# Split-precision first layer (high/low fp32r parts of Z and W_top1), a single one-hot buffer, and a reworked step program

A Trainium2 kernel in raw Bass, reviewed for correctness before it was run.

## The reference

~~~python
import numpy as np
import jax
import jax.numpy as jnp
def _softmax(x, axis=-1):
    return jax.nn.softmax(x, axis=axis)
def _gelu(x):
    return jax.nn.gelu(x, approximate=True)
def _silu(x):
    return jax.nn.silu(x)
def _sigmoid(x):
    return jax.nn.sigmoid(x)
def _layernorm(x, axis=-1, eps=1e-05):
    m = jnp.mean(x, axis=axis, keepdims=True)
    v = jnp.var(x, axis=axis, keepdims=True)
    return (x - m) / jnp.sqrt(v + eps)
def _scatter_add(tgt, idx, src, axis=0):
    return tgt.at[idx].add(src)
def _segment_sum(src, seg, n):
    return jax.ops.segment_sum(src, seg, n)
kernel_name = 'mk_dlrm_tower_d1_rec_r8_c0b0ef'
def setup_inputs(seed: int=0):
    np.random.seed(seed)
    _w = jnp.asarray
    def _rec_inputs():
        import jax
        import jax.numpy as jnp
        _tk = jax.random.key(seed)
        ids = jnp.stack([jax.random.randint(jax.random.fold_in(_tk, 200 + f), (512,), 0, v, jnp.int32) for f, v in enumerate([1000, 1000, 12500, 1250, 12500, 125000, 1250, 1000, 12500, 12500, 1000, 12500, 12500, 12500, 1250, 1250, 12500, 12500, 1000, 1000, 1000, 1000, 1000, 1000, 1000, 1000])], axis=1)
        tbl_0 = 0.05 * jax.random.normal(jax.random.fold_in(_tk, 500 + 0), (1000, 128), jnp.float32)
        tbl_1 = 0.05 * jax.random.normal(jax.random.fold_in(_tk, 500 + 1), (1000, 128), jnp.float32)
        tbl_2 = 0.05 * jax.random.normal(jax.random.fold_in(_tk, 500 + 2), (12500, 128), jnp.float32)
        tbl_3 = 0.05 * jax.random.normal(jax.random.fold_in(_tk, 500 + 3), (1250, 128), jnp.float32)
        tbl_4 = 0.05 * jax.random.normal(jax.random.fold_in(_tk, 500 + 4), (12500, 128), jnp.float32)
        tbl_5 = 0.05 * jax.random.normal(jax.random.fold_in(_tk, 500 + 5), (125000, 128), jnp.float32)
        tbl_6 = 0.05 * jax.random.normal(jax.random.fold_in(_tk, 500 + 6), (1250, 128), jnp.float32)
        tbl_7 = 0.05 * jax.random.normal(jax.random.fold_in(_tk, 500 + 7), (1000, 128), jnp.float32)
        tbl_8 = 0.05 * jax.random.normal(jax.random.fold_in(_tk, 500 + 8), (12500, 128), jnp.float32)
        tbl_9 = 0.05 * jax.random.normal(jax.random.fold_in(_tk, 500 + 9), (12500, 128), jnp.float32)
        tbl_10 = 0.05 * jax.random.normal(jax.random.fold_in(_tk, 500 + 10), (1000, 128), jnp.float32)
        tbl_11 = 0.05 * jax.random.normal(jax.random.fold_in(_tk, 500 + 11), (12500, 128), jnp.float32)
        tbl_12 = 0.05 * jax.random.normal(jax.random.fold_in(_tk, 500 + 12), (12500, 128), jnp.float32)
        tbl_13 = 0.05 * jax.random.normal(jax.random.fold_in(_tk, 500 + 13), (12500, 128), jnp.float32)
        tbl_14 = 0.05 * jax.random.normal(jax.random.fold_in(_tk, 500 + 14), (1250, 128), jnp.float32)
        tbl_15 = 0.05 * jax.random.normal(jax.random.fold_in(_tk, 500 + 15), (1250, 128), jnp.float32)
        tbl_16 = 0.05 * jax.random.normal(jax.random.fold_in(_tk, 500 + 16), (12500, 128), jnp.float32)
        tbl_17 = 0.05 * jax.random.normal(jax.random.fold_in(_tk, 500 + 17), (12500, 128), jnp.float32)
        tbl_18 = 0.05 * jax.random.normal(jax.random.fold_in(_tk, 500 + 18), (1000, 128), jnp.float32)
        tbl_19 = 0.05 * jax.random.normal(jax.random.fold_in(_tk, 500 + 19), (1000, 128), jnp.float32)
        tbl_20 = 0.05 * jax.random.normal(jax.random.fold_in(_tk, 500 + 20), (1000, 128), jnp.float32)
        tbl_21 = 0.05 * jax.random.normal(jax.random.fold_in(_tk, 500 + 21), (1000, 128), jnp.float32)
        tbl_22 = 0.05 * jax.random.normal(jax.random.fold_in(_tk, 500 + 22), (1000, 128), jnp.float32)
        tbl_23 = 0.05 * jax.random.normal(jax.random.fold_in(_tk, 500 + 23), (1000, 128), jnp.float32)
        tbl_24 = 0.05 * jax.random.normal(jax.random.fold_in(_tk, 500 + 24), (1000, 128), jnp.float32)
        tbl_25 = 0.05 * jax.random.normal(jax.random.fold_in(_tk, 500 + 25), (1000, 128), jnp.float32)
        _rk = jax.random.fold_in(_tk, 7)
        r_dense_proj = -0.000520686 + 1.00062 * jax.random.normal(jax.random.fold_in(_rk, 101), (512, 128), jnp.float32)
        W_top1 = 0.0405887 * jax.random.normal(jax.random.fold_in(_tk, 801), (607, 512), jnp.float32)
        W_top2 = 0.0441942 * jax.random.normal(jax.random.fold_in(_tk, 802), (512, 256), jnp.float32)
        W_top3 = 0.0625 * jax.random.normal(jax.random.fold_in(_tk, 803), (256, 1), jnp.float32)
        b_top1 = jnp.zeros((512,), jnp.float32)
        b_top2 = jnp.zeros((256,), jnp.float32)
        return (r_dense_proj, ids, tbl_0, tbl_1, tbl_2, tbl_3, tbl_4, tbl_5, tbl_6, tbl_7, tbl_8, tbl_9, tbl_10, tbl_11, tbl_12, tbl_13, tbl_14, tbl_15, tbl_16, tbl_17, tbl_18, tbl_19, tbl_20, tbl_21, tbl_22, tbl_23, tbl_24, tbl_25, W_top1, b_top1, W_top2, b_top2, W_top3)
    r_dense_proj, ids, tbl_0, tbl_1, tbl_2, tbl_3, tbl_4, tbl_5, tbl_6, tbl_7, tbl_8, tbl_9, tbl_10, tbl_11, tbl_12, tbl_13, tbl_14, tbl_15, tbl_16, tbl_17, tbl_18, tbl_19, tbl_20, tbl_21, tbl_22, tbl_23, tbl_24, tbl_25, W_top1, b_top1, W_top2, b_top2, W_top3 = _rec_inputs()
    def _L0_rec_setup():
        import jax, jax.numpy as jnp
        import numpy as np
        key = jax.random.key(seed)
        k1, k2 = jax.random.split(key)
        B, N_SPARSE, D = (2048, 26, 128)
        dense_proj = jax.random.normal(k1, (B, D), dtype=jnp.float32)
        sparse_embs = jax.random.normal(k2, (B, N_SPARSE, D), dtype=jnp.float32)
        return {'dense_proj': dense_proj, 'sparse_embs': sparse_embs}
    _L0_rec_all = _L0_rec_setup()
    _L0_rec_in = {k: v for k, v in _L0_rec_all.items() if k in ()}
    del _L0_rec_all
    return {'r_dense_proj': r_dense_proj, 'ids': ids, 'tbl_0': tbl_0, 'tbl_1': tbl_1, 'tbl_2': tbl_2, 'tbl_3': tbl_3, 'tbl_4': tbl_4, 'tbl_5': tbl_5, 'tbl_6': tbl_6, 'tbl_7': tbl_7, 'tbl_8': tbl_8, 'tbl_9': tbl_9, 'tbl_10': tbl_10, 'tbl_11': tbl_11, 'tbl_12': tbl_12, 'tbl_13': tbl_13, 'tbl_14': tbl_14, 'tbl_15': tbl_15, 'tbl_16': tbl_16, 'tbl_17': tbl_17, 'tbl_18': tbl_18, 'tbl_19': tbl_19, 'tbl_20': tbl_20, 'tbl_21': tbl_21, 'tbl_22': tbl_22, 'tbl_23': tbl_23, 'tbl_24': tbl_24, 'tbl_25': tbl_25, 'W_top1': W_top1, 'b_top1': b_top1, 'W_top2': W_top2, 'b_top2': b_top2, 'W_top3': W_top3}
def reference(r_dense_proj, ids, tbl_0, tbl_1, tbl_2, tbl_3, tbl_4, tbl_5, tbl_6, tbl_7, tbl_8, tbl_9, tbl_10, tbl_11, tbl_12, tbl_13, tbl_14, tbl_15, tbl_16, tbl_17, tbl_18, tbl_19, tbl_20, tbl_21, tbl_22, tbl_23, tbl_24, tbl_25, W_top1, b_top1, W_top2, b_top2, W_top3):
    import jax
    import jax.numpy as jnp
    def _L0_rec_ref(dense_proj, sparse_embs):
        import jax, jax.numpy as jnp
        import numpy as np
        all_vecs = jnp.concatenate([dense_proj[:, None, :], sparse_embs], axis=1)
        n = all_vecs.shape[1]
        interactions = jnp.einsum('bnd,bmd->bnm', all_vecs, all_vecs)
        rows, cols = np.triu_indices(n, k=1)
        interact_flat = interactions[:, rows, cols]
        return jnp.concatenate([dense_proj, interact_flat], axis=1)
    e = jnp.stack([tbl_0[ids[:, 0]], tbl_1[ids[:, 1]], tbl_2[ids[:, 2]], tbl_3[ids[:, 3]], tbl_4[ids[:, 4]], tbl_5[ids[:, 5]], tbl_6[ids[:, 6]], tbl_7[ids[:, 7]], tbl_8[ids[:, 8]], tbl_9[ids[:, 9]], tbl_10[ids[:, 10]], tbl_11[ids[:, 11]], tbl_12[ids[:, 12]], tbl_13[ids[:, 13]], tbl_14[ids[:, 14]], tbl_15[ids[:, 15]], tbl_16[ids[:, 16]], tbl_17[ids[:, 17]], tbl_18[ids[:, 18]], tbl_19[ids[:, 19]], tbl_20[ids[:, 20]], tbl_21[ids[:, 21]], tbl_22[ids[:, 22]], tbl_23[ids[:, 23]], tbl_24[ids[:, 24]], tbl_25[ids[:, 25]]], axis=1)
    z = _L0_rec_ref(r_dense_proj, e)
    z = z.reshape(z.shape[0], -1)
    h = jnp.concatenate([z, r_dense_proj], axis=1)
    h = jnp.maximum(h @ W_top1 + b_top1, 0.0)
    h = jnp.maximum(h @ W_top2 + b_top2, 0.0)
    y = h @ W_top3
    return y
_drawn_inputs = setup_inputs
def setup_inputs(seed=0):
    import zlib
    import numpy as np
    out = dict(_drawn_inputs(seed))
    spreads = {'b_top1': (0.0, 0.1), 'b_top2': (0.0, 0.1)}
    factors = {}
    for name, (base, spread) in spreads.items():
        noise = np.random.default_rng([zlib.crc32(name.encode()), seed]).standard_normal(out[name].shape)
        drawn = base * np.exp(spread * noise) if base else spread * noise
        out[name] = jnp.asarray(drawn.astype(out[name].dtype))
    for name, factor in factors.items():
        out[name] = (out[name] * factor).astype(out[name].dtype)
    return out
~~~

## The kernel before

This version passed the check below.

~~~python
import concourse.bass as bass
from concourse import mybir
from contextlib import ExitStack
P = 128
BATCH, D = 512, 128
NTAB = 26
NVEC = NTAB + 1
SLOTS = 32
H1, H2 = 512, 256
TILES = BATCH // P
QUADS = 4
NCOL = NVEC - 1
GROUPS = P // QUADS
GB = 8
NGB = GROUPS // GB
MH = (NCOL + 3) // 4
ONES_ROW = 96
KT = MH + 2
CH = 8
ONEHOT = [(0, 0), (1, 0), (7, 0), (10, 0), (18, 1), (19, 1), (20, 1)]
F32 = mybir.dt.float32
F32R = mybir.dt.float32r
I32 = mybir.dt.int32
ALU = mybir.AluOpType
ACT = mybir.ActivationFunctionType
_HOT = [f for f, _ in ONEHOT]
SLOT_VEC = [0] + [1 + f for f in range(NTAB) if f not in _HOT] + [1 + f for f in reversed(_HOT)]
SLOT_OF = {v - 1: s for s, v in enumerate(SLOT_VEC) if v}
def turns(t):
    n = NVEC - sum(t >= first for _, first in ONEHOT)
    return [range(b, min(b + 4, n)) for b in range(0, n, 4)]
def program():
    always = [i for i, (_, first) in enumerate(ONEHOT) if first == 0]
    later = [i for i, (_, first) in enumerate(ONEHOT) if first > 0]
    steps, rows0 = [("split", 0), ("split", 1)], list(range(len(turns(0))))
    for i in always:
        steps += [("onehot", i)]
        if i + 2 in always:
            steps += [("split", i + 2)]
        if rows0:
            steps += [("rows", 0, rows0.pop(0))]
    steps += [("rows", 0, b) for b in rows0]
    splits = later[:2]
    for t in range(TILES):
        after = t + 1 < TILES
        banks = list(range(len(turns(t + 1)))) if after else []
        half = len(banks) // 2
        steps += [("hidden", t - 1)] * (t > 0) + [("gram", t, 0)]
        if t == 0:
            steps += [("split", i) for i in splits]
        steps += [("second", t - 1)] * (t > 0) + [("gram", t, 1)]
        for k in (2, 3):
            if t == 0 and later:
                i = later.pop(0)
                steps += [("onehot", i)] + [("split", i + 2)] * (i + 2 < len(ONEHOT))
            steps += [("gram", t, k)]
        steps += [("rows", t + 1, b) for b in banks[:half]] + [("first", t), ("relu", t)]
        while t == 0 and later:
            steps += [("onehot", later.pop(0))]
        steps += [("rows", t + 1, b) for b in banks[half:]]
    return steps + [("hidden", TILES - 1), ("second", TILES - 1)]
PROGRAM = program()
EVENTS = [s for s in PROGRAM if s[0] in ("onehot", "rows", "hidden")]
FIRST_GRAM = EVENTS.index([s for s in PROGRAM[:PROGRAM.index(("gram", 0, 0))] if s in EVENTS][-1]) + 1
EMPTIER = ["act" if n < FIRST_GRAM or n % 2 else "dve" for n in range(len(EVENTS))]
def emptied(n):
    return EMPTIER[n], EMPTIER[:n + 1].count(EMPTIER[n])
def fills(t):
    return [n for n, s in enumerate(EVENTS)
            if s[0] == "rows" and s[1] == t or s[0] == "onehot" and ONEHOT[s[1]][1] <= t]
def pulls(quads):
    return [(j, mq, len(range(mq, NCOL, 4))) for j in quads for mq in range(4)]
def dlrm_tower(nc, dense, ids, hot_ids, hot_tables, tables, w1, w2, b2, w3, out):
    ctx = ExitStack()
    with ctx:
        def sb(name, shape, dtype=F32):
            return ctx.enter_context(nc.sbuf_tensor(name, shape, dtype))
        def pb(name, shape):
            return ctx.enter_context(nc.psum_tensor(name, shape, F32))
        def sem(name):
            return ctx.enter_context(nc.semaphore(name))
        idx = sb("idx", [P, TILES, NTAB], I32)
        ident = sb("ident", [P, P])
        vecs = sb("vecs", [P, 2, len(turns(0)) * 4, D])
        XT = sb("XT", [P, TILES, P, SLOTS])
        Z = sb("Z", [P, MH, P])
        row_i = sb("row_i", [P, CH], I32)
        row = sb("row", [P, CH])
        hot_id = sb("hot_id", [P, 2, BATCH], I32)
        raw = sb("raw", [P, 2, CH, D])
        high = sb("high", [P, 2, CH, D], F32R)
        low = sb("low", [P, 2, CH, D], F32R)
        hot = sb("hot", [P, 2, CH, BATCH], F32R)
        w1_sb = sb("w1_sb", [P, KT, H1])
        w2_sb = sb("w2_sb", [P, H1 // P, H2])
        b2_sb = sb("b2_sb", [P, H2])
        w3_sb = sb("w3_sb", [P, H2])
        h1 = sb("h1", [P, H1])
        h1T = sb("h1T", [P, H1 // P, P])
        h2 = sb("h2", [P, H2])
        h2r = sb("h2r", [P, H2])
        y = sb("y", [P, TILES])
        turn_ps = [pb(f"turn_ps{i}", [P, 4, P]) for i in range(2)]
        gram_ps = [pb(f"gram_ps{i}", [P, GB, P]) for i in range(2)]
        h1_ps = pb("h1_ps", [P, H1])
        h2_ps = pb("h2_ps", [P, 2 * H2])
        ids_in = sem("ids_in")
        dense_in = [sem(f"dense_in{t}") for t in range(TILES)]
        hot_id_in = [sem(f"hot_id_in{i}") for i in range(2)]
        raw_in = [sem(f"raw_in{i}") for i in range(2)]
        w1_in = sem("w1_in")
        w2_in = sem("w2_in")
        rows_in = sem("rows_in")
        gathered = [[sem(f"gathered{t}_{b}") for b in range(len(turns(t)))] for t in range(TILES)]
        ident_set = sem("ident_set")
        pads_set = sem("pads_set")
        row_set = sem("row_set")
        w1_added = sem("w1_added")
        high_set = sem("high_set")
        hot_set = sem("hot_set")
        turned = sem("turned")
        taken = {"act": sem("taken_act"), "dve": sem("taken_dve")}
        grams = sem("grams")
        pulled_dve = sem("pulled_dve")
        pulled_act = sem("pulled_act")
        h1_summed = sem("h1_summed")
        h1_ready = sem("h1_ready")
        h2_summed = sem("h2_summed")
        h2_biased = sem("h2_biased")
        h2_relued = sem("h2_relued")
        y_ready = sem("y_ready")
        y_stored = sem("y_stored")
        block = ctx.enter_context(nc.Block())
        @block.sync
        def _(sp):
            def load_hot(i):
                if i >= 2:
                    sp.wait_ge(hot_set, (CH + 1) * (i - 1))
                sp.dma_start(hot_id[:, i % 2, :], hot_ids[i, :].partition_broadcast(P)).then_inc(hot_id_in[i % 2], 16)
                sp.dma_start(raw[:, i % 2, :, :], hot_tables[i]).then_inc(raw_in[i % 2], 16)
            def load_dense(t):
                if t >= 2:
                    sp.wait_ge(turned, EVENTS.index(("rows", t - 2, 0)) + 1)
                sp.dma_start(vecs[:, t % 2, 0, :], dense[t * P:(t + 1) * P, :]).then_inc(dense_in[t], 16)
            sp.dma_start(idx[:], ids).then_inc(ids_in, 16)
            load_hot(0)
            load_dense(0)
            load_hot(1)
            load_dense(1)
            load_hot(2)
            load_hot(3)
            sp.dma_start(w1_sb[:], w1).then_inc(w1_in, 16)
            sp.dma_start(w2_sb[:], w2).then_inc(w2_in, 16)
            sp.dma_start(b2_sb[:], b2.partition_broadcast(P)).then_inc(rows_in, 16)
            sp.dma_start(w3_sb[:], w3.partition_broadcast(P)).then_inc(rows_in, 16)
            for i in range(4, len(ONEHOT)):
                load_hot(i)
            for t in range(2, TILES):
                load_dense(t)
            for t in range(TILES):
                sp.wait_ge(y_ready, t + 1)
                sp.dma_start(out[t * P:(t + 1) * P, :], y[:, t:t + 1]).then_inc(y_stored, 16)
            sp.wait_ge(y_stored, 16 * TILES)
        @block.gpsimd
        def _(pool):
            pool.iota(row_i[:], pattern=[[1, CH]], base=0, channel_multiplier=CH).then_inc(row_set, 1)
            pool.memset(ident[:], 0.0).then_inc(ident_set, 1)
            pool.wait_ge(ident_set, 1)
            pool.affine_select(out=ident[:], in_=ident[:], compare_op=ALU.not_equal, fill=1.0,
                               base=0, pattern=[[-1, P]], channel_multiplier=1).then_inc(ident_set, 1)
            pool.wait_ge(ids_in, 16)
            for t in range(TILES):
                for b, slots in enumerate(turns(t)):
                    if t >= 2:
                        pool.wait_ge(turned, EVENTS.index(("rows", t - 2, b)) + 1)
                    for slot in slots:
                        if slot >= 1:
                            f = SLOT_VEC[slot] - 1
                            pool.indirect_dma_start(
                                vecs[:, t % 2, slot, :], None, tables[f],
                                bass.IndirectOffsetOnAxis(ap=idx[:, t, f:f + 1], axis=0),
                            ).then_inc(gathered[t][b], 16)
        def empty(eng, name, copy, n):
            if EMPTIER[n] != name:
                return
            kind, bank = EVENTS[n][0], turn_ps[n % 2]
            eng.wait_ge(turned, n + 1)
            if kind == "onehot":
                table, first = ONEHOT[EVENTS[n][1]]
                ins = copy(XT[:, first:, :, SLOT_OF[table]],
                           bank[:, first:, :])
            elif kind == "rows":
                t, b = EVENTS[n][1:]
                slots = turns(t)[b]
                ins = copy(XT[:, t, :, slots[0]:slots[-1] + 1],
                           bank[:, 0:len(slots), :].rearrange("p f b -> p b f"))
            else:
                ins = copy(h1T[:], bank[:])
            ins.then_inc(taken[name], 1)
        def pull(eng, copy, quads, t, k, done):
            eng.wait_ge(grams, NGB * t + k + 1)
            for j, mq, n in pulls(quads):
                last = copy(
                    Z[32 * mq:32 * mq + 32, 0:n, 4 * GB * k + j:4 * GB * (k + 1):4].rearrange("p m g -> p g m"),
                    gram_ps[k % 2][32 * j:32 * j + 32, :, NCOL * j + mq:NCOL * (j + 1):4])
            last.then_inc(done, 1)
        @block.vector
        def _(dve):
            copy = nc.vector.tensor_copy
            dve.memset(XT[:, :, :, NVEC:SLOTS], 0.0).then_inc(pads_set, 1)
            dve.memset(Z[64:128, MH - 1, :], 0.0).then_inc(pads_set, 1)
            dve.wait_ge(pads_set, 2)
            dve.memset(Z[ONES_ROW:ONES_ROW + 1, MH - 1, :], 1.0).then_inc(pads_set, 1)
            dve.wait_ge(row_set, 1)
            copy(row[:], row_i[:]).then_inc(row_set, 1)
            dve.wait_ge(row_set, 2)
            def split(i):
                slot, first = i % 2, ONEHOT[i][1]
                dve.wait_ge(high_set, i + 1)
                if i >= 2:
                    dve.wait_ge(turned, EVENTS.index(("onehot", i - 2)) + 1)
                dve.tensor_tensor(low[:, slot], raw[:, slot], high[:, slot].bitcast(F32),
                                  ALU.subtract).then_inc(hot_set, 1)
                dve.wait_ge(hot_id_in[slot], 16 * (i // 2 + 1))
                for c in range(CH):
                    dve.tensor_scalar(hot[:, slot, c, first * P:], hot_id[:, slot, first * P:], row[:, c:c + 1], None,
                                      ALU.is_equal).then_inc(hot_set, 1)
            def last_layer(t):
                dve.wait_ge(h2_summed, t + 1)
                dve.tensor_tensor(h2[:], h2_ps[:, 0:H2], b2_sb[:], ALU.add).then_inc(h2_biased, 1)
                dve.wait_ge(h2_biased, t + 1)
                dve.tensor_scalar(h2r[:], h2[:], 0.0, None, ALU.max).then_inc(h2_relued, 1)
                dve.wait_ge(h2_relued, t + 1)
                dve.tensor_tensor_reduce(h2[:], h2r[:], w3_sb[:], 1.0, 0.0, ALU.mult, ALU.add,
                                         y[:, t:t + 1]).then_inc(y_ready, 1)
            for step in PROGRAM:
                kind, at = step[0], step[1:]
                if kind == "split":
                    split(*at)
                if kind == "gram":
                    pull(dve, copy, (0, 1), *at, pulled_dve)
                if step == ("gram", 0, 1):
                    dve.wait_ge(w1_in, 16)
                    dve.tensor_tensor(w1_sb[:, MH, :], w1_sb[:, MH, :], w1_sb[:, MH + 1, :],
                                      ALU.add).then_inc(w1_added, 1)
                    dve.wait_ge(rows_in, 32)
                if step in EVENTS:
                    empty(dve, "dve", copy, EVENTS.index(step))
                if kind == "second":
                    last_layer(*at)
        @block.scalar
        def _(act):
            def copy(o, i):
                return nc.scalar.activation(o, i, ACT.Copy)
            for step in PROGRAM:
                kind, at = step[0], step[1:]
                if kind == "split":
                    i = at[0]
                    act.wait_ge(raw_in[i % 2], 16 * (i // 2 + 1))
                    if i >= 2:
                        act.wait_ge(turned, EVENTS.index(("onehot", i - 2)) + 1)
                    copy(high[:, i % 2], raw[:, i % 2]).then_inc(high_set, 1)
                if step == ("gram", 0, 0):
                    act.wait_ge(pads_set, 3)
                if kind == "gram":
                    pull(act, copy, (2, 3), *at, pulled_act)
                if kind == "relu":
                    act.wait_ge(h1_summed, at[0] + 1)
                    nc.scalar.activation(h1[:], h1_ps[:], ACT.Relu).then_inc(h1_ready, 1)
                if step in EVENTS:
                    empty(act, "act", copy, EVENTS.index(step))
        @block.tensor
        def _(pe):
            def taken_out(n):
                name, count = emptied(n)
                pe.wait_ge(taken[name], count)
            def event(step):
                n = EVENTS.index(step)
                if n >= 2:
                    taken_out(n - 2)
                return turn_ps[n % 2]
            def onehot(i):
                bank, slot, first = event(("onehot", i)), i % 2, ONEHOT[i][1]
                for c in range(CH):
                    pe.wait_ge(hot_set, (CH + 1) * i + c + 2)
                    for part in (high, low):
                        mm = nc.tensor.matmul(bank[:, first:, :].rearrange("p t b -> p (t b)"), part[:, slot, c, :], hot[:, slot, c, first * P:],
                                              start=c == 0 and part is high, stop=c == CH - 1 and part is low)
                mm.then_inc(turned, 1)
            def rows(t, b):
                bank, slots = event(("rows", t, b)), turns(t)[b]
                if b == 0:
                    pe.wait_ge(dense_in[t], 16)
                pe.wait_ge(gathered[t][b], 16 * len([s for s in slots if s >= 1]))
                for i, slot in enumerate(slots):
                    mm = nc.tensor.transpose(bank[:, i, :], vecs[:, t % 2, slot, :], ident[:])
                mm.then_inc(turned, 1)
            def gram(t, k):
                if k == 0:
                    for name in taken:
                        counts = [emptied(n)[1] for n in fills(t) if EMPTIER[n] == name]
                        if counts:
                            pe.wait_ge(taken[name], max(counts))
                if t == k == 0:
                    pe.wait_ge(pads_set, 3)
                if NGB * t + k >= 2:
                    pe.wait_ge(pulled_dve, NGB * t + k - 1)
                    pe.wait_ge(pulled_act, NGB * t + k - 1)
                for g in range(GB):
                    s = QUADS * (GB * k + g)
                    mm = nc.tensor.matmul(gram_ps[k % 2][:, g, 0:QUADS * NCOL],
                                          XT[:, t, s:s + QUADS, :].rearrange("p b s -> p (b s)"),
                                          XT[:, t, s:s + QUADS, 1:NVEC], start=True, stop=True)
                mm.then_inc(grams, 1)
            def first(t):
                if t == 0:
                    pe.wait_ge(w1_added, 1)
                else:
                    pe.wait_ge(h1_ready, t)
                nc.tensor.matmul(h1_ps[:], XT[:, t, :, 0], w1_sb[:, MH, :], start=True, stop=False)
                pe.wait_ge(pulled_dve, NGB * (t + 1))
                pe.wait_ge(pulled_act, NGB * (t + 1))
                for mh in range(MH):
                    mm = nc.tensor.matmul(h1_ps[:], Z[:, mh, :], w1_sb[:, mh, :], start=False, stop=mh == MH - 1)
                mm.then_inc(h1_summed, 1)
            def hidden(t):
                bank = event(("hidden", t))
                pe.wait_ge(h1_ready, t + 1)
                for c in range(H1 // P):
                    mm = nc.tensor.transpose(bank[:, c, :], h1[:, c * P:(c + 1) * P], ident[:])
                mm.then_inc(turned, 1)
            def second(t):
                if t == 0:
                    pe.wait_ge(w2_in, 16)
                else:
                    pe.wait_ge(h2_biased, t)
                taken_out(EVENTS.index(("hidden", t)))
                for c in range(H1 // P):
                    mm = nc.tensor.matmul(h2_ps[:, 0:H2], h1T[:, c, :], w2_sb[:, c, :],
                                          start=c == 0, stop=c == H1 // P - 1)
                mm.then_inc(h2_summed, 1)
            pe.wait_ge(ident_set, 2)
            parts = {"onehot": onehot, "rows": rows, "gram": gram, "first": first, "hidden": hidden, "second": second}
            for step in PROGRAM:
                if step[0] in parts:
                    parts[step[0]](*step[1:])
def w1_rows():
    import numpy as np
    pairs = NVEC * (NVEC - 1) // 2
    bias, zero = D + pairs + D, D + pairs + D + 1
    rows = np.full((P, KT), zero)
    for n in range(NVEC):
        for m in range(n + 1, NVEC):
            mh, mq = divmod(m - 1, 4)
            a, b = sorted((SLOT_VEC[n], SLOT_VEC[m]))
            rows[32 * mq + n, mh] = D + a * (2 * NVEC - a - 1) // 2 + b - a - 1
    rows[ONES_ROW, MH - 1] = bias
    rows[:, MH] = np.arange(D)
    rows[:, MH + 1] = D + pairs + np.arange(D)
    return rows
def kernel(**inputs):
    import numpy as np
    import concourse.bacc as bacc
    from concourse.bass_utils import run_bass_kernel_spmd as run
    inputs = {k: np.asarray(v) for k, v in inputs.items()}
    w1 = np.concatenate([inputs["W_top1"], inputs["b_top1"][None, :], np.zeros((1, H1), np.float32)])[w1_rows()]
    hot = np.stack([np.pad(inputs[f"tbl_{f}"], ((0, P * CH - inputs[f"tbl_{f}"].shape[0]), (0, 0))) for f, _ in ONEHOT])
    arrays = {
        "dense": inputs["r_dense_proj"],
        "ids": inputs["ids"].reshape(TILES, P, NTAB).transpose(1, 0, 2),
        "hot_ids": inputs["ids"][:, [f for f, _ in ONEHOT]].T,
        "hot_tables": hot.reshape(len(ONEHOT), P, CH, D),
        "w1": w1,
        "w2": inputs["W_top2"].reshape(H1 // P, P, H2).transpose(1, 0, 2),
        "b2": inputs["b_top2"],
        "w3": inputs["W_top3"][:, 0],
    }
    arrays |= {f"tbl_{f}": inputs[f"tbl_{f}"] for f in range(NTAB)}
    arrays = {k: np.ascontiguousarray(v) for k, v in arrays.items()}
    nc = bacc.Bacc("TRN2", target_bir_lowering=False, num_devices=1)
    ap = {k: nc.dram_tensor(k, v.shape, mybir.dt.from_np(v.dtype), kind="ExternalInput").ap()
          for k, v in arrays.items()}
    out = nc.dram_tensor("y_out", (BATCH, 1), F32, kind="ExternalOutput").ap()
    dlrm_tower(nc, ap["dense"], ap["ids"], ap["hot_ids"], ap["hot_tables"], [ap[f"tbl_{f}"] for f in range(NTAB)],
               ap["w1"], ap["w2"], ap["b2"], ap["w3"], out)
    return run(nc, [arrays], core_ids=[0]).results[0]["y_out"]
~~~

## The change

The first top-MLP layer moves from plain fp32 matmuls to three fp32r products per weight block: high×high, high×low and low×high. ScalarE writes the rounded high part of Z and of `W_top1`, and VectorE subtracts to get the low part, chunk by chunk behind the Gram pulls. `W_top1` is streamed in five pieces through a two-deep raw buffer and split as it arrives. To make room, the one-hot matrix is kept once, with a per-chunk release semaphore, and the one-hot list shrinks from seven tables to five.

~~~diff
--- before.py
+++ after.py
@@ -14,11 +14,12 @@
 GB = 8
 NGB = GROUPS // GB
 MH = (NCOL + 3) // 4
 ONES_ROW = 96
-KT = MH + 2
+ZT = MH + 1
+W1P = (ZT + 2) // 2
 CH = 8
-ONEHOT = [(0, 0), (1, 0), (7, 0), (10, 0), (18, 1), (19, 1), (20, 1)]
+ONEHOT = [(0, 0), (1, 0), (7, 0), (10, 0), (18, 1)]
 F32 = mybir.dt.float32
 F32R = mybir.dt.float32r
 I32 = mybir.dt.int32
 ALU = mybir.AluOpType
@@ -31,34 +32,26 @@
     return [range(b, min(b + 4, n)) for b in range(0, n, 4)]
 def program():
     always = [i for i, (_, first) in enumerate(ONEHOT) if first == 0]
     later = [i for i, (_, first) in enumerate(ONEHOT) if first > 0]
-    steps, rows0 = [("split", 0), ("split", 1)], list(range(len(turns(0))))
+    rows = {t: [("rows", t, b) for b in range(len(turns(t)))] for t in range(TILES)}
+    steps = [("split", 0), ("split", 1)]
     for i in always:
-        steps += [("onehot", i)]
-        if i + 2 in always:
-            steps += [("split", i + 2)]
-        if rows0:
-            steps += [("rows", 0, rows0.pop(0))]
-    steps += [("rows", 0, b) for b in rows0]
-    splits = later[:2]
+        steps += [("onehot", i)] + [("split", i + 2)] * (i + 2 in always) + [rows[0].pop(0)]
+    steps += rows[0][:1] + [("w1", 0)] + rows[0][1:]
     for t in range(TILES):
-        after = t + 1 < TILES
-        banks = list(range(len(turns(t + 1)))) if after else []
-        half = len(banks) // 2
+        after = rows.get(t + 1, [])
+        half = len(after) // 2
         steps += [("hidden", t - 1)] * (t > 0) + [("gram", t, 0)]
-        if t == 0:
-            steps += [("split", i) for i in splits]
+        steps += [("w1", 1)] * (t == 0)
         steps += [("second", t - 1)] * (t > 0) + [("gram", t, 1)]
-        for k in (2, 3):
-            if t == 0 and later:
-                i = later.pop(0)
-                steps += [("onehot", i)] + [("split", i + 2)] * (i + 2 < len(ONEHOT))
-            steps += [("gram", t, k)]
-        steps += [("rows", t + 1, b) for b in banks[:half]] + [("first", t), ("relu", t)]
-        while t == 0 and later:
-            steps += [("onehot", later.pop(0))]
-        steps += [("rows", t + 1, b) for b in banks[half:]]
+        steps += [("w1", 2)] * (t == 0)
+        steps += [("gram", t, 2)]
+        steps += [("w1", 3)] * (t == 0)
+        steps += [("gram", t, 3)]
+        steps += [("w1", 4)] * (t == 0)
+        steps += after[:half] + [("first", t)] + [("split", i) for i in later if t == 0] + [("relu", t)]
+        steps += [("onehot", i) for i in later if t == 0] + after[half:]
     return steps + [("hidden", TILES - 1), ("second", TILES - 1)]
 PROGRAM = program()
 EVENTS = [s for s in PROGRAM if s[0] in ("onehot", "rows", "hidden")]
 FIRST_GRAM = EVENTS.index([s for s in PROGRAM[:PROGRAM.index(("gram", 0, 0))] if s in EVENTS][-1]) + 1
@@ -83,16 +76,20 @@
         ident = sb("ident", [P, P])
         vecs = sb("vecs", [P, 2, len(turns(0)) * 4, D])
         XT = sb("XT", [P, TILES, P, SLOTS])
         Z = sb("Z", [P, MH, P])
+        Zh = sb("Zh", [P, ZT, P], F32R)
+        Zl = sb("Zl", [P, ZT, P], F32R)
         row_i = sb("row_i", [P, CH], I32)
         row = sb("row", [P, CH])
         hot_id = sb("hot_id", [P, 2, BATCH], I32)
         raw = sb("raw", [P, 2, CH, D])
         high = sb("high", [P, 2, CH, D], F32R)
         low = sb("low", [P, 2, CH, D], F32R)
-        hot = sb("hot", [P, 2, CH, BATCH], F32R)
-        w1_sb = sb("w1_sb", [P, KT, H1])
+        hot = sb("hot", [P, CH, BATCH], F32R)
+        w1_raw = sb("w1_raw", [P, 2, 2, H1])
+        w1h = sb("w1h", [P, ZT, H1], F32R)
+        w1l = sb("w1l", [P, ZT, H1], F32R)
         w2_sb = sb("w2_sb", [P, H1 // P, H2])
         b2_sb = sb("b2_sb", [P, H2])
         w3_sb = sb("w3_sb", [P, H2])
         h1 = sb("h1", [P, H1])
@@ -107,17 +104,22 @@
         ids_in = sem("ids_in")
         dense_in = [sem(f"dense_in{t}") for t in range(TILES)]
         hot_id_in = [sem(f"hot_id_in{i}") for i in range(2)]
         raw_in = [sem(f"raw_in{i}") for i in range(2)]
-        w1_in = sem("w1_in")
+        w1_in = [sem(f"w1_in{p}") for p in range(2)]
         w2_in = sem("w2_in")
         rows_in = sem("rows_in")
         gathered = [[sem(f"gathered{t}_{b}") for b in range(len(turns(t)))] for t in range(TILES)]
         ident_set = sem("ident_set")
         pads_set = sem("pads_set")
         row_set = sem("row_set")
         w1_added = sem("w1_added")
         high_set = sem("high_set")
+        w1_high = sem("w1_high")
+        w1_low = sem("w1_low")
+        z_high = sem("z_high")
+        z_low = sem("z_low")
+        hot_used = sem("hot_used")
         hot_set = sem("hot_set")
         turned = sem("turned")
         taken = {"act": sem("taken_act"), "dve": sem("taken_dve")}
         grams = sem("grams")
@@ -148,13 +150,23 @@
             load_hot(1)
             load_dense(1)
             load_hot(2)
             load_hot(3)
-            sp.dma_start(w1_sb[:], w1).then_inc(w1_in, 16)
+            def load_w1(p):
+                n = min(2, ZT + 1 - 2 * p)
+                if p >= 2:
+                    sp.wait_ge(w1_low, p - 1)
+                sp.dma_start(w1_raw[:, p % 2, 0:n, :], w1[:, 2 * p:2 * p + n, :]).then_inc(w1_in[p % 2], 16)
+            load_w1(0)
+            load_w1(1)
             sp.dma_start(w2_sb[:], w2).then_inc(w2_in, 16)
             sp.dma_start(b2_sb[:], b2.partition_broadcast(P)).then_inc(rows_in, 16)
             sp.dma_start(w3_sb[:], w3.partition_broadcast(P)).then_inc(rows_in, 16)
-            for i in range(4, len(ONEHOT)):
+            if len(ONEHOT) > 4:
+                load_hot(4)
+            for p in range(2, W1P):
+                load_w1(p)
+            for i in range(5, len(ONEHOT)):
                 load_hot(i)
             for t in range(2, TILES):
                 load_dense(t)
             for t in range(TILES):
@@ -203,8 +215,10 @@
                 last = copy(
                     Z[32 * mq:32 * mq + 32, 0:n, 4 * GB * k + j:4 * GB * (k + 1):4].rearrange("p m g -> p g m"),
                     gram_ps[k % 2][32 * j:32 * j + 32, :, NCOL * j + mq:NCOL * (j + 1):4])
             last.then_inc(done, 1)
+        def samples(k):
+            return slice(4 * GB * k, 4 * GB * (k + 1))
         @block.vector
         def _(dve):
             copy = nc.vector.tensor_copy
             dve.memset(XT[:, :, :, NVEC:SLOTS], 0.0).then_inc(pads_set, 1)
@@ -222,10 +236,32 @@
                 dve.tensor_tensor(low[:, slot], raw[:, slot], high[:, slot].bitcast(F32),
                                   ALU.subtract).then_inc(hot_set, 1)
                 dve.wait_ge(hot_id_in[slot], 16 * (i // 2 + 1))
                 for c in range(CH):
-                    dve.tensor_scalar(hot[:, slot, c, first * P:], hot_id[:, slot, first * P:], row[:, c:c + 1], None,
+                    if i >= 1 and c < CH - 1:
+                        dve.wait_ge(hot_used, (CH - 1) * (i - 1) + c + 1)
+                    elif i >= 1:
+                        dve.wait_ge(turned, EVENTS.index(("onehot", i - 1)) + 1)
+                    dve.tensor_scalar(hot[:, c, first * P:], hot_id[:, slot, first * P:], row[:, c:c + 1], None,
                                       ALU.is_equal).then_inc(hot_set, 1)
+            def w1_piece(p):
+                n, raw1 = min(2, ZT + 1 - 2 * p), w1_raw[:, p % 2]
+                dve.wait_ge(w1_in[p % 2], 16 * (p // 2 + 1))
+                if p == 0:
+                    dve.tensor_tensor(raw1[:, 0, :], raw1[:, 0, :], raw1[:, 1, :], ALU.add).then_inc(w1_added, 1)
+                    n, to = 1, 0
+                else:
+                    to = 2 * p - 1
+                dve.wait_ge(w1_high, p + 1)
+                dve.tensor_tensor(w1l[:, to:to + n, :], raw1[:, 0:n, :], w1h[:, to:to + n, :].bitcast(F32),
+                                  ALU.subtract).then_inc(w1_low, 1)
+            def lows(t, k):
+                dve.wait_ge(z_high, NGB * t + k + 1)
+                if k == 0:
+                    dve.tensor_tensor(Zl[:, MH, :], XT[:, t, :, 0], Zh[:, MH, :].bitcast(F32), ALU.subtract)
+                at = samples(k)
+                dve.tensor_tensor(Zl[:, 0:MH, at], Z[:, :, at], Zh[:, 0:MH, at].bitcast(F32),
+                                  ALU.subtract).then_inc(z_low, 1)
             def last_layer(t):
                 dve.wait_ge(h2_summed, t + 1)
                 dve.tensor_tensor(h2[:], h2_ps[:, 0:H2], b2_sb[:], ALU.add).then_inc(h2_biased, 1)
                 dve.wait_ge(h2_biased, t + 1)
@@ -238,13 +274,17 @@
                 if kind == "split":
                     split(*at)
                 if kind == "gram":
                     pull(dve, copy, (0, 1), *at, pulled_dve)
-                if step == ("gram", 0, 1):
-                    dve.wait_ge(w1_in, 16)
-                    dve.tensor_tensor(w1_sb[:, MH, :], w1_sb[:, MH, :], w1_sb[:, MH + 1, :],
-                                      ALU.add).then_inc(w1_added, 1)
+                if kind == "gram":
+                    if at[1] >= 1:
+                        lows(at[0], at[1] - 1)
+                    if at[1] == NGB - 1:
+                        lows(*at)
+                if step == ("gram", 0, 0):
                     dve.wait_ge(rows_in, 32)
+                if kind == "w1":
+                    w1_piece(*at)
                 if step in EVENTS:
                     empty(dve, "dve", copy, EVENTS.index(step))
                 if kind == "second":
                     last_layer(*at)
@@ -262,9 +302,23 @@
                     copy(high[:, i % 2], raw[:, i % 2]).then_inc(high_set, 1)
                 if step == ("gram", 0, 0):
                     act.wait_ge(pads_set, 3)
                 if kind == "gram":
-                    pull(act, copy, (2, 3), *at, pulled_act)
+                    t, k = at
+                    pull(act, copy, (2, 3), t, k, pulled_act)
+                    if k == 0:
+                        copy(Zh[:, MH, :], XT[:, t, :, 0])
+                    act.wait_ge(pulled_act, NGB * t + k + 1)
+                    act.wait_ge(pulled_dve, NGB * t + k + 1)
+                    copy(Zh[:, 0:MH, samples(k)], Z[:, :, samples(k)]).then_inc(z_high, 1)
+                if kind == "w1":
+                    p = at[0]
+                    n, to = (min(2, ZT + 1 - 2 * p), 2 * p - 1) if p else (1, 0)
+                    if p:
+                        act.wait_ge(w1_in[p % 2], 16 * (p // 2 + 1))
+                    else:
+                        act.wait_ge(w1_added, 1)
+                    copy(w1h[:, to:to + n, :], w1_raw[:, p % 2, 0:n, :]).then_inc(w1_high, 1)
                 if kind == "relu":
                     act.wait_ge(h1_summed, at[0] + 1)
                     nc.scalar.activation(h1[:], h1_ps[:], ACT.Relu).then_inc(h1_ready, 1)
                 if step in EVENTS:
@@ -283,11 +337,12 @@
                 bank, slot, first = event(("onehot", i)), i % 2, ONEHOT[i][1]
                 for c in range(CH):
                     pe.wait_ge(hot_set, (CH + 1) * i + c + 2)
                     for part in (high, low):
-                        mm = nc.tensor.matmul(bank[:, first:, :].rearrange("p t b -> p (t b)"), part[:, slot, c, :], hot[:, slot, c, first * P:],
+                        mm = nc.tensor.matmul(bank[:, first:, :].rearrange("p t b -> p (t b)"),
+                                              part[:, slot, c, :], hot[:, c, first * P:],
                                               start=c == 0 and part is high, stop=c == CH - 1 and part is low)
-                mm.then_inc(turned, 1)
+                    mm.then_inc(hot_used if c < CH - 1 else turned, 1)
             def rows(t, b):
                 bank, slots = event(("rows", t, b)), turns(t)[b]
                 if b == 0:
                     pe.wait_ge(dense_in[t], 16)
@@ -312,17 +367,22 @@
                                           XT[:, t, s:s + QUADS, :].rearrange("p b s -> p (b s)"),
                                           XT[:, t, s:s + QUADS, 1:NVEC], start=True, stop=True)
                 mm.then_inc(grams, 1)
             def first(t):
-                if t == 0:
-                    pe.wait_ge(w1_added, 1)
-                else:
+                if t >= 1:
                     pe.wait_ge(h1_ready, t)
-                nc.tensor.matmul(h1_ps[:], XT[:, t, :, 0], w1_sb[:, MH, :], start=True, stop=False)
-                pe.wait_ge(pulled_dve, NGB * (t + 1))
-                pe.wait_ge(pulled_act, NGB * (t + 1))
+                pe.wait_ge(w1_low, W1P)
+                pe.wait_ge(z_low, NGB * t + 1)
+                nc.tensor.matmul(h1_ps[:], Zh[:, MH, :], w1h[:, 0, :], start=True, stop=False)
+                nc.tensor.matmul(h1_ps[:], Zh[:, MH, :], w1l[:, 0, :], start=False, stop=False)
+                nc.tensor.matmul(h1_ps[:], Zl[:, MH, :], w1h[:, 0, :], start=False, stop=False)
+                pe.wait_ge(z_high, NGB * (t + 1))
                 for mh in range(MH):
-                    mm = nc.tensor.matmul(h1_ps[:], Z[:, mh, :], w1_sb[:, mh, :], start=False, stop=mh == MH - 1)
+                    nc.tensor.matmul(h1_ps[:], Zh[:, mh, :], w1h[:, 1 + mh, :], start=False, stop=False)
+                    nc.tensor.matmul(h1_ps[:], Zh[:, mh, :], w1l[:, 1 + mh, :], start=False, stop=False)
+                pe.wait_ge(z_low, NGB * (t + 1))
+                for mh in range(MH):
+                    mm = nc.tensor.matmul(h1_ps[:], Zl[:, mh, :], w1h[:, 1 + mh, :], start=False, stop=mh == MH - 1)
                 mm.then_inc(h1_summed, 1)
             def hidden(t):
                 bank = event(("hidden", t))
                 pe.wait_ge(h1_ready, t + 1)
@@ -347,17 +407,17 @@
 def w1_rows():
     import numpy as np
     pairs = NVEC * (NVEC - 1) // 2
     bias, zero = D + pairs + D, D + pairs + D + 1
-    rows = np.full((P, KT), zero)
+    rows = np.full((P, 2 + MH), zero)
     for n in range(NVEC):
         for m in range(n + 1, NVEC):
             mh, mq = divmod(m - 1, 4)
             a, b = sorted((SLOT_VEC[n], SLOT_VEC[m]))
-            rows[32 * mq + n, mh] = D + a * (2 * NVEC - a - 1) // 2 + b - a - 1
-    rows[ONES_ROW, MH - 1] = bias
-    rows[:, MH] = np.arange(D)
-    rows[:, MH + 1] = D + pairs + np.arange(D)
+            rows[32 * mq + n, 2 + mh] = D + a * (2 * NVEC - a - 1) // 2 + b - a - 1
+    rows[ONES_ROW, 2 + MH - 1] = bias
+    rows[:, 0] = np.arange(D)
+    rows[:, 1] = D + pairs + np.arange(D)
     return rows
 def kernel(**inputs):
     import numpy as np
     import concourse.bacc as bacc
~~~

## The check

The check is the build for the chip, then a run in the instruction-level simulator with its race detector on. The run must end, and the outputs must be finite and agree with the reference within bounds. The ways it can end:

A. it passes
B. a data race: two accesses to the same memory (SBUF, PSUM or DRAM) that nothing orders, a PSUM bank conflict among them
C. a semaphore race: a wait that different increments can meet, or an increment or clear that is not ordered with a wait and can change what the wait sees
D. deadlock or hang: instructions wait on each other for ever, whether the build finds the cycle, the simulator stops, or the run times out
E. NaN or inf turns up in an output or on the way
F. wrong values: finite, but they differ from the reference by more than the check allows
G. a read of memory that was never written or still holds another tile's data, or an access out of bounds
H. the build refuses the kernel: no space, an operand or instruction that the hardware rules do not allow, or a check of the builder such as low-precision accumulation
I. the chip stops the program with an error

## The review, before the run

**One-hot buffer, now single.** VectorE writes `hot[:, c]` and TensorE reads it.
- Each `onehot` call increments `hot_used` for c = 0..6 and `turned` for c = 7.
- `split(i)` waits `hot_used >= 7(i-1)+c+1` for c < 7, and `turned >= index(onehot i-1)+1` for c = 7. The counts agree for i = 1..4.
- The last increment sits on the low-part matmul, so both readers are finished.
- `split(1)` stands before `onehot 0` in the program. It needs only TensorE's `onehot 0`, which needs only `split(0)`, so there is no cycle. `split(3)` needs `onehot 2`, event 4, which waits for event 2; ScalarE empties that before its own split 3.

**W1 pieces.** `n = min(2, 9-2p)` gives 2, 2, 2, 2, 1, and the DRAM tensor has 9 blocks.
- Destinations: piece 0 goes to block 0 after the add. Pieces 1..4 go to `2p-1`, which is 1–2, 3–4, 5–6 and 7. `first` reads `1 + mh`, up to 7, and `w1_rows` shifts by 2 to match.
- Reuse of `w1_raw[p % 2]`: `load_w1(p)` waits `w1_low >= p-1`, so piece p-2 is finished. VectorE had waited for `w1_high`, so ScalarE's read is covered too.
- `w1_in[0]` reaches 16, 32, 48, and each load is issued only after the previous level was waited for. No wait can be met by other increments.
- On SP, `load_hot(4)` waits `hot_set >= 27`, reached at the end of split 2, so it does not block `load_w1(2)`.

**Z, Zh, Zl within a tile.**
- ScalarE copies `Z[:, :, samples(k)]` after both `pulled_*` reach 4t+k+1. VectorE subtracts after `z_high >= 4t+k+1`. Chunks are 32 disjoint columns, and each pull stays inside its chunk.
- `Zh[:, MH]` carries no increment, but it precedes the k = 0 copy on the same engine. Its source `XT[:, t, :, 0]` is ordered through `grams`, since `gram(t, 0)` waited for every `taken`.
- `z_high` and `z_low` each gain 4 per tile. `first` waits 4t+1, then 4(t+1).

**Z, Zh, Zl across tiles.**
- ScalarE's `relu` step waits `h1_summed >= t+1` before it touches tile t+1. That covers TensorE's reads and, through `z_low`, VectorE's reads of Z and Zh.
- VectorE rewrites Z only after `lows(t, 3)` saw `z_high` = 4t+4. It rewrites Zl after the next tile's `z_high`, which follows that `relu`.

**Deadlock.**
- ScalarE and VectorE walk the same program. In each gram step both pull before waiting on the other. In piece 0 the handshake is add, `w1_added`, copy, `w1_high`, subtract.
- `first(0)` waits `w1_low >= 5`; piece 4 precedes it and needs no later TensorE work.
- Events: 33 in all, `FIRST_GRAM` = 10. Bank reuse through `taken_out(n-2)` closes, including event 13 (`onehot 4`) and event 17 (`hidden 0`).

**PSUM.** Two `turn_ps` banks, four for `gram_ps`, one each for `h1_ps` and `h2_ps`: eight. `h1_ps` holds one group with a single `start=True`. Concurrent Gram pulls read different quadrants, as before.

**SBUF.** The sum is 201,200 bytes per partition. The Trainium skill's SBUF page gives about 208 KiB (212,992) usable, so it fits. A double `hot` buffer would not.

**Uninitialised reads.** `Z[64:128, 6]` is memset, the ones row is set, and ScalarE waits `pads_set` 3. All other Z elements are pulled. Slots 27..31 of XT are zero.

**Dtypes.** Both operands of every new fp32r matmul are F32R tensors, written by an ACT copy or a DVE subtract, as `high` and `low` already were. Shapes are 128×128 by 128×512.

**Numerics.** Only low×low is dropped, a second-order term. Five hot tables give 23 row slots in tile 0 and 22 later, and `vecs` holds 24. Table 18 is gathered for tile 0 and one-hot afterwards.

**Least trusted place:** the release of the single `hot` buffer through two semaphores, with the SBUF budget next.

A 88%, B 3%, C 1%, D 2%, E 0.5%, F 2%, G 0.5%, H 2.5%, I 0.5%.

Forecast: A.

## The result

The version passed the check.

## Why

The version passed, and the printed code closes each risky place named below. No run shows a part left out, so each slip below is reasoned from the code and not run.

**Single one-hot buffer.** Before VectorE refills chunk c for table i, it waits `hot_used, (CH - 1) * (i - 1) + c + 1`, or, for c = 7, `turned` past `onehot i-1`. The release `mm.then_inc(hot_used if c < CH - 1 else turned, 1)` sits after the part loop, so it is attached to the low-part matmul, the second reader. A release on the high-part matmul, or a threshold one lower, would let VectorE overwrite a chunk that TensorE still reads.

**Waiting across engines in `split(3)`.** VectorE stands at `split(3)`, ahead of `("onehot", 2)` in the step list, yet waits for that step's matmuls. TensorE needs event 2 emptied for them. ScalarE empties events 0 to 9, and event 2 comes before its own split 3, so nothing closes a circle.

**W1 through two raw slots.** `load_w1(p)` waits `w1_low, p - 1`. VectorE raises that count only after `w1_high`, so both readers of the slot are finished. The five pieces carry 2, 2, 2, 2 and 1 blocks, nine in all, and `w1_low` ends at W1P = 5, the value `first` waits for.

**Queue order on SP.** VectorE now waits `rows_in, 32` at `("gram", 0, 0)`, before piece 1. SP issues b2 and w3 before `load_w1(2)` and the later pieces. Had they come after that loop, `load_w1(3)` would wait for piece 1 while VectorE waited for rows that SP had not issued: a deadlock.

**Z, Zh and Zl.** In each gram step both engines pull before ScalarE waits for both counts and copies the chunk. VectorE waits `z_high` before it subtracts. `lows` runs one step late, and chunk 3 is caught up by `if at[1] == NGB - 1`. Without that line, `z_low` would stop one short and `first` would hang at `NGB * (t + 1)`. Across tiles, ScalarE's wait on `h1_summed` at `relu` precedes any new write to Zh. VectorE's next write to Zl waits for a `z_high` that ScalarE raises later still.

**Space.** The SBUF tensors come to 201,200 bytes per partition. With `hot` still double they would come to 217,584, above the 212,992 that the review takes as usable.

**Values.** Of the four products of high and low parts, low×low is the one left out; the low parts are themselves written as F32R, so any rounding of them is lost too. `w1_rows` shifts its blocks by two, and `first` reads block 0 and `1 + mh`, which agrees with `to = 2 * p - 1`. A destination one block off would leave unwritten a block that `first` reads; two blocks exchanged would give finite but wrong sums.

The evidence does not settle how near the result came to the bounds, how many bits the fp32r rounding keeps, or whether the change gains any time.

## On a chip

A simulator pass leaves open how a chip rounds the fp32r operands and what precision the three products keep; nothing shown measures that. It also leaves open the writes that carry no increment of their own, such as `copy(Zh[:, MH, :], XT[:, t, :, 0])`, which lean on a later instruction of the same engine to announce them. The Trainium skill's page "VectorE: DVE Perf Modes" reports stale reads on trn2 between consecutive Vector instructions without a semaphore, but it does not measure this exact pattern.

## The review in hindsight

The forecast was right. The step that decided it was counting each new semaphore to its end (`hot_used` at 7 per table, `w1_low` to 5, `z_high` and `z_low` at 4 per tile) and then asking what each wait needs from the other engines. The `split(3)` case was worked out with event numbers, and the SBUF sum of 201,200 bytes is correct.

There is a real gap in the ordering check. The change moves VectorE's `rows_in` wait from `("gram", 0, 1)` to `("gram", 0, 0)` and splits the W1 load into pieces that wait on VectorE. The review checked `load_hot(4)` against `load_w1(2)`, but not the b2 and w3 loads against `rows_in`. They are safe because SP issues both before the waiting pieces. That order deserved a line, since the reverse would deadlock.

The place named as least trusted, the release through two semaphores, held.

## What to carry to other kernels

When a change cuts a double buffer to a single one, check that the release sits on the last reader of each piece and that the refill's threshold counts every earlier trip. When one load becomes several that wait on a consumer, walk the issuing queue in order and check that everything the consumer waits for earlier is issued ahead of the blocked load. When work runs one step late, check that the final step also does the leftover piece, so the count reaches the value waited for.
